# Deeper PSUM buffering for the V projection, an earlier query-weight load and split, a later bias wait, and a reordered attention inner step

A Trainium2 kernel in raw Bass, reviewed for correctness before it was run.

## The reference

~~~python
import numpy as np
import jax
import jax.numpy as jnp
def _softmax(x, axis=-1):
    return jax.nn.softmax(x, axis=axis)
def _gelu(x):
    return jax.nn.gelu(x, approximate=True)
def _silu(x):
    return jax.nn.silu(x)
def _sigmoid(x):
    return jax.nn.sigmoid(x)
def _layernorm(x, axis=-1, eps=1e-05):
    m = jnp.mean(x, axis=axis, keepdims=True)
    v = jnp.var(x, axis=axis, keepdims=True)
    return (x - m) / jnp.sqrt(v + eps)
def _scatter_add(tgt, idx, src, axis=0):
    return tgt.at[idx].add(src)
def _segment_sum(src, seg, n):
    return jax.ops.segment_sum(src, seg, n)
kernel_name = 'mk_flamingo_gated_d1_seqx_r4_1bb2ea'
def setup_inputs(seed: int=0):
    np.random.seed(seed)
    _w = jnp.asarray
    def _rec_inputs():
        import jax
        import jax.numpy as jnp
        _rk = jax.random.key(seed)
        x = 7.22e-05 + 1 * jax.random.normal(jax.random.fold_in(_rk, 1), (4, 512, 256), jnp.float32)
        _lenS = 512 - jax.random.randint(jax.random.fold_in(_rk, 7), (4,), 0, max(1, 512 // 4) + 1, jnp.int32)
        _lenS2 = 1601 - jax.random.randint(jax.random.fold_in(_rk, 8), (4,), 0, max(1, 1601 // 4) + 1, jnp.int32)
        _ctx_1024P = jax.random.normal(jax.random.fold_in(_rk, 11), (4, 16, 256), jnp.float32)
        _ctx_1024c = jax.random.dirichlet(jax.random.fold_in(_rk, 511), 0.3 * jnp.ones((16,), jnp.float32), (4, 1601))
        _ctx_1024t = jnp.einsum('bsk,bkd->bsd', _ctx_1024c, _ctx_1024P)
        _ctx_1024t = _ctx_1024t * jax.lax.rsqrt(jnp.mean(jnp.square(_ctx_1024t)) + 1e-12) * 0.953939
        ctx_1024 = 4.13588e-05 + 0.999923 * (_ctx_1024t + 0.3 * jax.random.normal(jax.random.fold_in(_rk, 611), (4, 1601, 256), jnp.float32))
        _g = jax.random.normal(jax.random.fold_in(_rk, 9001), (2, 1), jnp.float32)
        _g = jnp.sign(_g) * jnp.maximum(jnp.abs(_g), 1.0) + (_g == 0) * 1.0
        g_xattn = _g[0]
        g_ffn = _g[1]
        return (x, ctx_1024, g_xattn, g_ffn)
    x, ctx_1024, g_xattn, g_ffn = _rec_inputs()
    def _L0_xattn_setup():
        import jax, jax.numpy as jnp
        import numpy as np
        D_MODEL = 256
        H = 16
        D_K = D_MODEL // H
        def _split_heads(x):
            b, s, d = x.shape
            return x.reshape(b, s, H, D_K).transpose(0, 2, 1, 3)
        key = jax.random.key(seed)
        ks = jax.random.split(key, 11)
        B, S = (4, 512)
        scale = 1.0 / np.sqrt(D_MODEL)
        inp = {'q': jax.random.normal(ks[0], (B, S, D_MODEL), jnp.float32), 'k': jax.random.normal(ks[1], (B, S, D_MODEL), jnp.float32), 'v': jax.random.normal(ks[2], (B, S, D_MODEL), jnp.float32), 'wq': jax.random.normal(ks[3], (D_MODEL, D_MODEL), jnp.float32) * scale, 'bq': jax.random.normal(ks[4], (D_MODEL,), jnp.float32) * 0.02, 'wk': jax.random.normal(ks[5], (D_MODEL, D_MODEL), jnp.float32) * scale, 'bk': jax.random.normal(ks[6], (D_MODEL,), jnp.float32) * 0.02, 'wv': jax.random.normal(ks[7], (D_MODEL, D_MODEL), jnp.float32) * scale, 'bv': jax.random.normal(ks[8], (D_MODEL,), jnp.float32) * 0.02, 'wo': jax.random.normal(ks[9], (D_MODEL, D_MODEL), jnp.float32) * scale, 'bo': jax.random.normal(ks[10], (D_MODEL,), jnp.float32) * 0.02}
        return inp
    _L0_xattn_all = _L0_xattn_setup()
    _L0_xattn_in = {k: v for k, v in _L0_xattn_all.items() if k in ('wq', 'bq', 'wk', 'bk', 'wv', 'bv', 'wo', 'bo')}
    del _L0_xattn_all
    def _L0_ffn_setup():
        import jax, jax.numpy as jnp
        import numpy as np
        ALPHA = 1.5
        TEMP = 1.0
        N_ITER = 25
        THRESH = 1e-09
        def entmax_bisect(X, alpha=ALPHA, n_iter=N_ITER):
            d = X.shape[-1]
            inv_am1 = 1.0 / (alpha - 1.0)
            Xs = X * (alpha - 1.0)
            max_val = jnp.max(Xs, axis=-1, keepdims=True)
            tau_lo = max_val - 1.0
            tau_hi = max_val - (1.0 / d) ** (alpha - 1.0)
            f_lo = jnp.sum(jnp.maximum(Xs - tau_lo, 0.0) ** inv_am1, axis=-1, keepdims=True) - 1.0
            def body(i, carry):
                tau_lo, dm, _ = carry
                dm = dm * 0.5
                tau_m = tau_lo + dm
                f_m = jnp.sum(jnp.maximum(Xs - tau_m, 0.0) ** inv_am1, axis=-1, keepdims=True) - 1.0
                tau_lo = jnp.where(f_m * f_lo >= 0.0, tau_m, tau_lo)
                return (tau_lo, dm, tau_m)
            dm0 = tau_hi - tau_lo
            _, _, tau_m = jax.lax.fori_loop(0, n_iter, body, (tau_lo, dm0, tau_lo))
            p = jnp.maximum(Xs - tau_m, 0.0) ** inv_am1
            return p / jnp.sum(p, axis=-1, keepdims=True)
        key = jax.random.key(seed)
        ks = jax.random.split(key, 8)
        B, S, D, E = (2, 256, 256, 8)
        F = 4 * D
        return {'x': jax.random.normal(ks[0], (B, S, D), jnp.float32), 'Wr': jax.random.normal(ks[1], (D, E), jnp.float32) * 0.02, 'br': jnp.zeros((E,), jnp.float32), 'W1': jax.random.normal(ks[2], (E, D, F), jnp.float32) * 0.02, 'b1': jnp.zeros((E, F), jnp.float32), 'W2': jax.random.normal(ks[3], (E, F, D), jnp.float32) * 0.02, 'b2': jnp.zeros((E, D), jnp.float32)}
    _L0_ffn_all = _L0_ffn_setup()
    _L0_ffn_in = {k: v for k, v in _L0_ffn_all.items() if k in ('Wr', 'br', 'W1', 'b1', 'W2', 'b2')}
    del _L0_ffn_all
    return {'x': x, 'ctx_1024': ctx_1024, 'g_xattn': g_xattn, 'g_ffn': g_ffn, 'L0_xattn_wq': _L0_xattn_in['wq'], 'L0_xattn_bq': _L0_xattn_in['bq'], 'L0_xattn_wk': _L0_xattn_in['wk'], 'L0_xattn_bk': _L0_xattn_in['bk'], 'L0_xattn_wv': _L0_xattn_in['wv'], 'L0_xattn_bv': _L0_xattn_in['bv'], 'L0_xattn_wo': _L0_xattn_in['wo'], 'L0_xattn_bo': _L0_xattn_in['bo'], 'L0_ffn_Wr': _L0_ffn_in['Wr'], 'L0_ffn_br': _L0_ffn_in['br'], 'L0_ffn_W1': _L0_ffn_in['W1'], 'L0_ffn_b1': _L0_ffn_in['b1'], 'L0_ffn_W2': _L0_ffn_in['W2'], 'L0_ffn_b2': _L0_ffn_in['b2']}
def reference(x, ctx_1024, g_xattn, g_ffn, L0_xattn_wq, L0_xattn_bq, L0_xattn_wk, L0_xattn_bk, L0_xattn_wv, L0_xattn_bv, L0_xattn_wo, L0_xattn_bo, L0_ffn_Wr, L0_ffn_br, L0_ffn_W1, L0_ffn_b1, L0_ffn_W2, L0_ffn_b2):
    import jax
    import jax.numpy as jnp
    def _L0_xattn_ref(q, k, v, wq, bq, wk, bk, wv, bv, wo, bo):
        import jax, jax.numpy as jnp
        import numpy as np
        D_MODEL = 256
        H = 16
        D_K = D_MODEL // H
        def _split_heads(x):
            b, s, d = x.shape
            return x.reshape(b, s, H, D_K).transpose(0, 2, 1, 3)
        qh = _split_heads(q @ wq + bq)
        kh = _split_heads(k @ wk + bk)
        vh = _split_heads(v @ wv + bv)
        scores = jnp.einsum('bhsk,bhtk->bhst', qh, kh) / np.sqrt(D_K)
        attn = jax.nn.softmax(scores, axis=-1)
        wv_ = jnp.einsum('bhst,bhtk->bhsk', attn, vh)
        b, h, s, dk = wv_.shape
        cv = wv_.transpose(0, 2, 1, 3).reshape(b, s, h * dk)
        return cv @ wo + bo
    def _L0_ffn_ref(x, Wr, br, W1, b1, W2, b2):
        import jax, jax.numpy as jnp
        import numpy as np
        ALPHA = 1.5
        TEMP = 1.0
        N_ITER = 25
        THRESH = 1e-09
        def entmax_bisect(X, alpha=ALPHA, n_iter=N_ITER):
            d = X.shape[-1]
            inv_am1 = 1.0 / (alpha - 1.0)
            Xs = X * (alpha - 1.0)
            max_val = jnp.max(Xs, axis=-1, keepdims=True)
            tau_lo = max_val - 1.0
            tau_hi = max_val - (1.0 / d) ** (alpha - 1.0)
            f_lo = jnp.sum(jnp.maximum(Xs - tau_lo, 0.0) ** inv_am1, axis=-1, keepdims=True) - 1.0
            def body(i, carry):
                tau_lo, dm, _ = carry
                dm = dm * 0.5
                tau_m = tau_lo + dm
                f_m = jnp.sum(jnp.maximum(Xs - tau_m, 0.0) ** inv_am1, axis=-1, keepdims=True) - 1.0
                tau_lo = jnp.where(f_m * f_lo >= 0.0, tau_m, tau_lo)
                return (tau_lo, dm, tau_m)
            dm0 = tau_hi - tau_lo
            _, _, tau_m = jax.lax.fori_loop(0, n_iter, body, (tau_lo, dm0, tau_lo))
            p = jnp.maximum(Xs - tau_m, 0.0) ** inv_am1
            return p / jnp.sum(p, axis=-1, keepdims=True)
        B, S, D = x.shape
        xt = x.reshape(B * S, D)
        logits = (xt @ Wr + br) / TEMP
        gates = entmax_bisect(logits)
        gates = jnp.where(gates > THRESH, gates, 0.0)
        h = jax.nn.relu(jnp.einsum('td,edf->etf', xt, W1) + b1[:, None, :])
        y = jnp.einsum('etf,efd->etd', h, W2) + b2[:, None, :]
        out = jnp.einsum('etd,te->td', y, gates)
        return out.reshape(B, S, D)
    x = x + jnp.tanh(g_xattn[0]) * _L0_xattn_ref(_layernorm(x, axis=-1), ctx_1024, ctx_1024, L0_xattn_wq, L0_xattn_bq, L0_xattn_wk, L0_xattn_bk, L0_xattn_wv, L0_xattn_bv, L0_xattn_wo, L0_xattn_bo)
    x = x + jnp.tanh(g_ffn[0]) * _L0_ffn_ref(_layernorm(x, axis=-1), L0_ffn_Wr, L0_ffn_br, L0_ffn_W1, L0_ffn_b1, L0_ffn_W2, L0_ffn_b2)
    return x
_drawn_inputs = setup_inputs
def setup_inputs(seed=0):
    import zlib
    import numpy as np
    out = dict(_drawn_inputs(seed))
    spreads = {'L0_ffn_br': (0.0, 0.34), 'L0_ffn_b1': (0.0, 0.432), 'L0_ffn_b2': (0.0, 0.1)}
    factors = {'L0_xattn_bq': 8.0, 'L0_xattn_bk': 8.0, 'L0_xattn_bv': 4.311, 'L0_xattn_bo': 3.861}
    for name, (base, spread) in spreads.items():
        noise = np.random.default_rng([zlib.crc32(name.encode()), seed]).standard_normal(out[name].shape)
        drawn = base * np.exp(spread * noise) if base else spread * noise
        out[name] = jnp.asarray(drawn.astype(out[name].dtype))
    for name, factor in factors.items():
        out[name] = (out[name] * factor).astype(out[name].dtype)
    return out
~~~

## The kernel before

This version passed the check below.

Parts that the change does not touch are left out, as marked.

~~~python
import concourse.bass as bass
from concourse import mybir
from contextlib import ExitStack
fp32 = mybir.dt.float32
f32r = mybir.dt.float32r
bf16 = mybir.dt.bfloat16
ALU = mybir.AluOpType
ACT = mybir.ActivationFunctionType
AX = mybir.AxisListType
def flamingo_block(nc, x, ctx, g_xattn, g_ffn, wq, bq, wk, bk, wv, bv, wo, bo,
                   Wr, br, W1, b1, W2, b2, out):
    B, S, D = x.shape
    T = ctx.shape[1]
    H = 16
    DK = D // H
    E, F = b1.shape
    KT = D // 128
    ST = S // 128
    NT = B * ST
    TP = 124
    TN = -(-T // TP)
    CT = 4
    CW = CT * TP
    NC = -(-T // CW)
    HG = 4
    NG = H // HG
    STRIP = 32
    KPARTS = (0, 0, 1, 1, 0, 2)
    QPARTS = (0, 1, 0, 1, 2, 0)
    NB = len(KPARTS)
    KS = NB * DK
    KM = KS + 3
    HALF = (T + 1) // 2
    FT = F // 128
    TBS = S
    NTB = B * S // TBS
    EPS = 1e-5
    BISECT = 25
    THRESH = 1e-9
    def tile_rows(n):
        return min(TP, T - n * TP)
    def chunk_cols(c):
        return min(CW, T - c * CW)
    kd = nc.dram_tensor("k_parts_dram", (B, 3, D, T), bf16).ap()
    qd = nc.dram_tensor("q_parts_dram", (B, 3, D, S), bf16).ap()
    vd = nc.dram_tensor("v_strips_dram", (B, 128, NG * TN * HG * STRIP), fp32).ap()
    with ExitStack() as es:
        def sb(name, shape, dt=fp32):
            return es.enter_context(nc.sbuf_tensor(name, shape, dt))
        def sem(name):
            return es.enter_context(nc.semaphore(name))
        psum = es.enter_context(nc.psum_tensor("psum", [128, 8 * 512], fp32))
        bank = [psum[:, 512 * i:512 * i + 512] for i in range(8)]
        pv_acc = bank[7]
        ident = sb("ident", [128, 128])
        ident_bf = sb("ident_bf", [128, 128], bf16)
        x_all = sb("x_all", [128, NT, D])
        a_st = sb("a_st", [128, ST, D])
        BROWS = E * FT + 2 * KT
# ... lines 60 to 87 left out
        EARLY = 2
        def stack(i):
            return (nc.sbuf_tensor(f"k_st{i}", [128, HG, T + T % 2], bf16), nc.sbuf_tensor(f"q_st{i}", [128, HG, S], bf16))
# ... lines 91 to 96 left out
        ONE = 1
        FROM_ONE = ("rstd_made", "parts_made", "rest_made", "full_made", "c_lo", "v_made",
# ... lines 99 to 109 left out
        def again(buf, dtype, n, pattern=None, **sizes):
            flat = buf.rearrange("p a b -> p (a b)")
            if dtype != buf.dtype:
                flat = flat[:, 0:n * 4 // mybir.dt.size(buf.dtype)].bitcast(dtype)
            return flat[:, 0:n].rearrange(pattern, **sizes) if pattern else flat[:, 0:n]
        w1_raw = again(early[0][0][:, :, :], fp32, KT * F, "p (k f) -> p k f", k=KT)
        w2_raw = again(early[1][0][:, :, :], fp32, FT * D, "p (f d) -> p f d", f=FT)
# ... lines 117 to 124 left out
        with ExitStack() as ph:
            def sb0(name, shape, dt=fp32):
                return ph.enter_context(nc.sbuf_tensor(name, shape, dt))
            w_raw = [sb0(f"w_raw{i}", [128, KT, D]) for i in range(3)]
            w_hi = [sb0(f"w_hi{i}", [128, KT, D], f32r) for i in range(3)]
            w_lo = [sb0(f"w_lo{i}", [128, KT, D], f32r) for i in range(3)]
            ctx_in = sb0("ctx_in", [128, TN, D])
            cT_hi = sb0("cT_hi", [128, KT, T + 1], f32r)
# ... lines 133 to 136 left out
            full = [sb0(f"full{m}", [128, S]) for m in range(KT)]
            rest = [sb0(f"rest{m}", [128, S]) for m in range(KT)]
            kp = [sb0(f"kp{i}", [128, 3, KT, CW], bf16) for i in range(2)]
            qp = sb0("qp", [128, 3, KT, S], bf16)
            v_out = sb0("v_out", [128, NG, TN, HG, STRIP])
            JOBS = [("k", 0), ("k", 1), ("q", 0), ("k", 2), ("k", 3)]
            NJ = 2 * len(JOBS)
            def job_cols(kind, c):
                return chunk_cols(c) if kind == "k" else S
            def job_out(kind, c, part, m):
                return kp[c % 2][:, part, m, 0:chunk_cols(c)] if kind == "k" else qp[:, part, m, :]
            job_at = {job: 2 * i for i, job in enumerate(JOBS)}
            with nc.Block() as block:
                @block.sync
                def _(eng):
                    def load_ctx(b, c):
                        tiles = [n for n in range(CT * c, min(CT * c + CT, TN))]
                        rows = tile_rows(tiles[0])
                        src = ctx[b, c * CW:c * CW + chunk_cols(c), :]
                        eng.dma_start(ctx_in[0:rows, tiles[0]:tiles[-1] + 1, :],
                                      src.rearrange("(n p) d -> p n d", p=rows)).then_inc(S_(f"ctx_in{c}"), 16)
                    def store_k(b, c):
                        for part in range(3):
                            eng.dma_start(
                                kd[b, part, :, c * CW:c * CW + chunk_cols(c)].rearrange("(m p) t -> p m t", p=128),
                                kp[c % 2][:, part, :, 0:chunk_cols(c)]).then_inc(S_(f"kp_out{c % 2}"), 16)
                    def store_v(b, c):
                        tiles = slice(CT * c, min(CT * c + CT, TN))
                        eng.wait_ge(S_("v_made"), ONE + b * TN + tiles.stop)
                        eng.dma_start(vd[b, :, :].rearrange("p (g n e) -> p g n e", g=NG, n=TN)[:, :, tiles, :],
                                      v_out[:, :, tiles, :, :].rearrange("p g n h c -> p g n (h c)"))\
                           .then_inc(S_(f"v_out_done{c}"), 16)
# ... lines 169 to 171 left out
                    def batch(b, load_next):
# ... lines 173 to 181 left out
                        for kind, c in JOBS:
                            eng.wait_ge(S_("parts_made"), ONE + b * NJ + job_at[kind, c] + 2)
                            if kind == "k":
                                store_k(b, c)
                                store_v(b, c)
                                if c in (0, 1):
                                    nxt(c + 2)
                            else:
                                for part in range(3):
                                    eng.dma_start(qd[b, part, :, :].rearrange("(m p) t -> p m t", p=128),
                                                  qp[:, part, :, :]).then_inc(S_("qp_out"), 16)
                    def load_w(i):
                        eng.dma_start(w_raw[i][:, :, :], (wq, wk, wv)[i].rearrange("(k p) n -> p k n", p=128))\
                           .then_inc(S_(f"w_in{i}"), 16)
                    load_ctx(0, 0)
                    load_w(1)
                    eng.dma_start(bias_rows[E * FT:E * FT + KT, :], bk.rearrange("(m p) -> m p", p=128))\
                       .then_inc(S_("bias_in"), 16)
                    eng.dma_start(bias_rows[E * FT + KT:BROWS, :], bq.rearrange("(m p) -> m p", p=128))\
                       .then_inc(S_("bias_in"), 16)
                    eng.dma_start(bias_rows[0:E * FT, :], b1.rearrange("e (f p) -> (e f) p", p=128))\
                       .then_inc(S_("bias_in"), 16)
                    for name in FROM_ONE:
                        eng.sem_inc(S_(name), ONE)
                    load_w(2)
                    load_ctx(0, 1)
                    eng.dma_start(bv_b[:, :], bv.rearrange("(a n) -> a n", a=1).broadcast_to([128, D]))\
                       .then_inc(S_("bv_in"), 16)
                    load_x(0)
                    load_w(0)
                    for c in range(2, NC):
                        load_ctx(0, c)
                    eng.dma_start(bo_b[:, :], bo.rearrange("(a n) -> a n", a=1).broadcast_to([128, D]))\
                       .then_inc(S_("late_in"), 16)
                    eng.dma_start(br_b[:, :], br.rearrange("(a n) -> a n", a=1).broadcast_to([128, E]))\
                       .then_inc(S_("late_in"), 16)
                    eng.dma_start(wr_raw[:, :, :], Wr.rearrange("(k p) n -> p k n", p=128)).then_inc(S_("late_in"), 16)
                    eng.dma_start(wo_raw[:, :, :], wo.rearrange("(k p) n -> p k n", p=128)).then_inc(S_("late_in"), 16)
                    for i, g in enumerate((g_xattn, g_ffn)):
                        eng.dma_start(gates_raw[:, i:i + 1], g.rearrange("(a n) -> a n", a=1).broadcast_to([128, 1]))\
                           .then_inc(S_("late_in"), 16)
                    with eng.Fori(0, B - 1) as b:
# ... lines 224 to 249 left out
                        eng.tensor_scalar(vpe[:, :], mv[:, :, 1], EPS, None, ALU.add).then_inc(S_("var_made"), 1)
                        eng.wait_ge(S_("var_made"), b + 1)
                        eng.tensor_tensor(rstd[:, :], vpe[:, :], neg_half[:, :], ALU.pow).then_inc(S_("rstd_made"), 1)
                        for kind, c in JOBS:
                            for m in range(KT):
                                i, w = job_at[kind, c] + m, job_cols(kind, c)
                                eng.wait_ge(S_("first_made"), b * NJ + i + 1)
                                eng.wait_ge(S_("parts_made"), ONE + b * NJ + max(i - 1, 0))
                                eng.tensor_tensor(rest[m][:, 0:w], full[m][:, 0:w], job_out(kind, c, 0, m),
                                                  ALU.subtract).then_inc(S_("rest_made"), 1)
                @block.scalar
                def _(eng):
                    for i in (1, 2, 0):
                        eng.wait_ge(S_(f"w_in{i}"), 16)
                        eng.activation(w_hi[i][:, :, :], w_raw[i][:, :, :], ACT.Copy).then_inc(S_("w_hi"), 1)
                    eng.wait_ge(S_("bias_turned"), 1)
                    eng.activation(bias_c[:, :], bank[7][:, 0:BROWS], ACT.Copy).then_inc(S_("bias_made"), 1)
                    eng.wait_ge(S_("bias_made"), 1)
                    def hi(b, c, k):
                        eng.wait_ge(S_("ctx_tr"), b * 2 * NC + 2 * c + k + 1)
                        eng.activation(cT_hi[:, k, c * CW:c * CW + chunk_cols(c)], bank[k][:, 0:chunk_cols(c)],
                                       ACT.Copy).then_inc(S_("c_hi"), 1)
                    def job(b, kind, c, m):
                        i, w = job_at[kind, c] + m, job_cols(kind, c)
                        eng.wait_ge(S_("proj_made"), b * NJ + i + 1)
                        eng.wait_ge(S_("rest_made"), ONE + b * NJ + max(i - 1, 0))
                        bias = bk_c if kind == "k" else bq_c
                        src = bank[2 + m] if kind == "k" else bank[6 + m]
                        eng.activation(full[m][:, 0:w], src[:, 0:w], ACT.Identity,
                                       bias=bias[:, m:m + 1]).then_inc(S_("full_made"), 1)
                    with eng.Fori(0, B) as b:
# ... lines 281 to 285 left out
                        for k in range(KT):
                            eng.wait_ge(S_("x_tr"), ONE + b * KT + k + 1)
                            eng.activation(xT_hi[:, k, :], bank[6 + k], ACT.Copy).then_inc(S_("x_hi"), 1)
                        for k in range(KT):
                            hi(b, 2, k)
                        job(b, "k", 1, 0)
                        job(b, "k", 1, 1)
                        job(b, "q", 0, 0)
                        job(b, "q", 0, 1)
                        for k in range(KT):
                            hi(b, 3, k)
                        for c in (2, 3):
                            job(b, "k", c, 0)
                            job(b, "k", c, 1)
                @block.vector
                def _(eng):
                    for n, i in enumerate((1, 2, 0)):
                        eng.wait_ge(S_("w_hi"), n + 1)
                        eng.tensor_tensor(w_lo[i][:, :, :], w_raw[i][:, :, :], w_hi[i][:, :, :].bitcast(fp32),
                                          ALU.subtract).then_inc(S_("w_lo"), 1)
                    def lo(b, c, k):
                        cols = slice(c * CW, c * CW + chunk_cols(c))
                        eng.wait_ge(S_("c_hi"), b * 2 * NC + 2 * c + k + 1)
                        eng.tensor_tensor(cT_lo[:, k, cols], bank[k][:, 0:chunk_cols(c)],
                                          cT_hi[:, k, cols].bitcast(fp32), ALU.subtract).then_inc(S_("c_lo"), 1)
                    def first(b, kind, c, m):
                        i, w = job_at[kind, c] + m, job_cols(kind, c)
                        eng.wait_ge(S_("full_made"), ONE + b * NJ + i + 1)
                        if m == 0:
                            if kind == "k":
                                eng.wait_ge(S_(f"kp_out{c % 2}"), ONE + (b * 2 + c // 2) * 48)
                            else:
                                eng.wait_ge(S_("qp_out"), ONE + b * 48)
                        eng.tensor_copy(job_out(kind, c, 0, m), full[m][:, 0:w]).then_inc(S_("first_made"), 1)
                    def others(b, kind, c, m):
                        i, w = job_at[kind, c] + m, job_cols(kind, c)
                        eng.wait_ge(S_("rest_made"), ONE + b * NJ + i + 1)
                        eng.tensor_copy(job_out(kind, c, 1, m), rest[m][:, 0:w]).then_inc(S_("second_made"), 1)
                        eng.wait_ge(S_("second_made"), b * NJ + i + 1)
                        eng.tensor_tensor(job_out(kind, c, 2, m), rest[m][:, 0:w], job_out(kind, c, 1, m),
                                          ALU.subtract).then_inc(S_("parts_made"), 1)
                    def v_rows(b, n):
                        rows = tile_rows(n)
                        if n % CT == 0:
                            eng.wait_ge(S_(f"v_out_done{n // CT}"), ONE + b * 16)
                        eng.wait_ge(S_("v_proj"), b * TN + n + 1)
                        eng.tensor_tensor(v_out[0:rows, :, n, :, 0:DK],
                                          bank[4 + n % 2][0:rows, 0:D].rearrange("p (g h c) -> p g h c", g=NG, h=HG),
                                          bv_b[0:rows, :].rearrange("p (g h c) -> p g h c", g=NG, h=HG),
                                          ALU.add).then_inc(S_("v_made"), 1)
                    def kv(b, c, amid=None):
                        first(b, "k", c, 0)
                        first(b, "k", c, 1)
                        tiles = list(range(CT * c, min(CT * c + CT, TN)))
                        for m in range(KT):
                            for n in tiles[2 * m:2 * m + 2]:
                                v_rows(b, n)
                            others(b, "k", c, m)
                            if amid and m == 0:
                                amid(b)
# ... lines 346 to 353 left out
                    with eng.Fori(0, B) as b:
# ... lines 355 to 369 left out
                        for k in range(KT):
                            eng.wait_ge(S_("x_hi"), b * KT + k + 1)
                            eng.tensor_tensor(xT_lo[:, k, :], bank[6 + k], xT_hi[:, k, :].bitcast(fp32),
                                              ALU.subtract).then_inc(S_("x_lo"), 1)
                        lo(b, 2, 0)
# ... lines 375 to 379 left out
                        lo(b, 3, 1)
                        others(b, "q", 0, 0)
                        others(b, "q", 0, 1)
                        kv(b, 2)
                        kv(b, 3)
                        eng.wait_ge(S_("xn_made"), b * ST + ST)
                @block.tensor
                def _(eng):
                    eng.wait_ge(S_("consts"), 2)
                    eng.wait_ge(S_("bias_in"), 48)
                    eng.transpose(bank[7][:, 0:BROWS], bias_rows[:, :], ident[0:BROWS, 0:BROWS])\
                       .then_inc(S_("bias_turned"), 1)
                    eng.wait_ge(S_("bias_made"), 1)
                    def turn_ctx(b, c):
                        tiles = list(range(CT * c, min(CT * c + CT, TN)))
                        eng.wait_ge(S_(f"ctx_in{c}"), b * 16 + 16)
                        for k in range(KT):
                            eng.wait_ge(S_("c_lo"), ONE + b * 2 * NC + (2 * c - 2 + k + 1 if c else 0))
                            for n in tiles:
                                rows = tile_rows(n)
                                o = (n - tiles[0]) * TP
                                last = eng.transpose(bank[k][:, o:o + rows], ctx_in[0:rows, n, 128 * k:128 * k + 128],
                                                     ident[0:rows, 0:rows])
                            last.then_inc(S_("ctx_tr"), 1)
                    def three(out_ap, lhs, rhs):
                        n = 0
                        for k in range(KT):
# ... lines 407 to 410 left out
                    def project_k(b, c):
                        cols = slice(c * CW, c * CW + chunk_cols(c) + chunk_cols(c) % 2)
                        w = chunk_cols(c) + chunk_cols(c) % 2
                        eng.wait_ge(S_("c_lo"), ONE + b * 2 * NC + 2 * c + 2)
                        for m in range(KT):
                            eng.wait_ge(S_("full_made"), ONE + b * NJ + (job_at["k", c - 1] + m + 1 if c else 0))
                            three(bank[2 + m][:, 0:w],
                                  lambda a, k: (w_hi, w_lo)[a][1][:, k, 128 * m:128 * m + 128],
                                  lambda a, k: (cT_hi, cT_lo)[a][:, k, cols]).then_inc(S_("proj_made"), 1)
                    def project_v(b, c):
                        for n in range(CT * c, min(CT * c + CT, TN)):
                            rows = tile_rows(n)
                            eng.wait_ge(S_("v_made"), ONE + b * TN + (n - 1 if n > 1 else 0))
                            three(bank[4 + n % 2][0:rows, 0:D],
                                  lambda a, k: (cT_hi, cT_lo)[a][:, k, n * TP:n * TP + rows],
                                  lambda a, k: (w_hi, w_lo)[a][2][:, k, :]).then_inc(S_("v_proj"), 1)
                    eng.wait_ge(S_("pad_zero"), 2)
                    with eng.Fori(0, B) as b:
                        turn_ctx(b, 0)
                        turn_ctx(b, 1)
                        eng.wait_ge(S_("w_lo"), 1)
                        project_k(b, 0)
                        eng.wait_ge(S_("w_lo"), 2)
                        project_v(b, 0)
                        eng.wait_ge(S_("xn_made"), b * ST + ST)
                        for k in range(KT):
                            eng.wait_ge(S_("full_made"), ONE + b * NJ)
                            for i in range(ST):
                                last = eng.transpose(bank[6 + k][:, 128 * i:128 * i + 128],
                                                     xn[:, i, 128 * k:128 * k + 128], ident[:, :])
                            last.then_inc(S_("x_tr"), 1)
                        turn_ctx(b, 2)
                        project_k(b, 1)
                        project_v(b, 1)
                        eng.wait_ge(S_("x_lo"), b * KT + KT)
                        eng.wait_ge(S_("w_lo"), 3)
                        for m in range(KT):
                            three(bank[6 + m],
                                  lambda a, k: (w_hi, w_lo)[a][0][:, k, 128 * m:128 * m + 128],
                                  lambda a, k: (xT_hi, xT_lo)[a][:, k, :]).then_inc(S_("proj_made"), 1)
                        turn_ctx(b, 3)
                        project_k(b, 2)
                        project_v(b, 2)
                        project_k(b, 3)
                        project_v(b, 3)
        x2T_hi, x2T_lo = [es.enter_context(nc.sbuf_tensor(f"x2T_{p}", [128, KT, NT * 128], f32r)) for p in ("hi", "lo")]
        logits = es.enter_context(nc.sbuf_tensor("logits", [128, NT, E], fp32))
        rT_hi, rT_lo = [es.enter_context(nc.sbuf_tensor(f"rT_{p}", [128, KT, S], f32r)) for p in ("hi", "lo")]
        y_st = es.enter_context(nc.sbuf_tensor("y_st", [128, ST, D], fp32))
        slot = [psum[:, 0:1024], psum[:, 1024:2048], psum[:, 3072:4096]]
        def tail_items(g):
            return [(kind, g) for kind in
                    ("attn_turn", "out_proj", "residual", "row_stats", "y_norm", "y_turn", "route")]
        def turn_rows(eng, rows, sl):
            for k in range(KT):
                for i in range(ST):
                    last = eng.transpose(slot[sl][:, S * k + 128 * i:S * k + 128 * i + 128],
                                         rows[:, i, 128 * k:128 * k + 128], ident[:, :])
            return last
        def three_passes(eng, out_ap, lhs, rhs):
# ... lines 471 to 476 left out
        def pe_attn_turn(eng, b, pos, sl):
            eng.wait_ge(S_("attn_made"), ONE + (b + 1) * NG)
            eng.wait_ge(S_("slot_read"), pos - 1)
            turn_rows(eng, a_st, sl).then_inc(S_("slot_made"), 1)
# ... lines 481 to 524 left out
        def dve_residual(eng, b, pos, sl):
            eng.wait_ge(S_("slot_read"), pos)
            rows = x_all[:, bass.ds(b * ST, ST), :].rearrange("p i d -> p (i d)")
            eng.scalar_tensor_tensor(rows, y_st[:, :, :].rearrange("p i d -> p (i d)"), tg[:, 0:1],
                                     rows, ALU.mult, ALU.add).then_inc(S_("x2_made"), 1)
        def dve_row_stats(eng, b, pos, sl):
            wait_apart(eng, S_("x2_made"), b + 1)
# ... lines 532 to 552 left out
        TAIL_PE = dict(attn_turn=pe_attn_turn, out_proj=pe_out_proj, y_turn=pe_y_turn, route=pe_route)
        TAIL_ACT = dict(attn_turn=act_rows_hi(0), y_turn=act_rows_hi(1))
        TAIL_DVE = dict(attn_turn=dve_rows_lo(0), out_proj=dve_out_proj, residual=dve_residual,
# ... lines 556 to 565 left out
        TILES = NG * TN
        EXPS = TILES * HG
        PR = 4
        LAG_V = 2
        UNITS = HG * ST * 2
        TAIL_AT = (12, 16, 18, 20, 25, 28, 33)
        LEAD = 14
        TURN_AT = 3
        O_AT = 8
        ITEMS = UNITS + 2
        with ExitStack() as ph:
            def sb1(name, shape, dt=fp32):
                return ph.enter_context(nc.sbuf_tensor(name, shape, dt))
            stacks = early + [[ph.enter_context(t) for t in stack(i)] for i in range(EARLY, NG)]
            k_st, q_st = [st[0] for st in stacks], [st[1] for st in stacks]
            v_st = [sb1(f"v_st{i}", [128, TN, HG * STRIP]) for i in range(2)]
# ... lines 582 to 605 left out
            PROLOGUE = units((0, 0), 0, UNITS) + head_start((0, 0), (0, 1))
# ... lines 607 to 627 left out
            PROLOGUE_TURN = PROLOGUE.index(("turn", (0, 0))) + 1
            LAST_OUTPUT = slot_base(B - 1, NG - 1) + 1
# ... lines 630 to 644 left out
            with nc.Block() as block:
# ... lines 646 to 688 left out
                def _(eng):
# ... lines 690 to 692 left out
                    def group(b, hg):
                        items = [it for it in numbered(b, hg) if it[1][0] not in TAIL_DVE or it[1][0] in TAIL_PE]
                        for n in range(TN):
                            tt, rows = hg * TN + n, tile_rows(n)
                            todo = [it for it in items if it[0] == n]
                            def one():
                                if todo:
                                    _, (kind, g, *_), pos, sl = todo.pop(0)
# ... lines 701 to 719 left out
                    over_groups(eng, group)
                    copy_output(B * NG - 1)
                @block.vector
                def _(eng):
                    def maximum(b, hg, u, pos, sl):
                        h, st, half = u // (2 * ST), u // 2 % ST, u % 2
                        w = T - HALF if half else HALF
                        eng.wait_ge(S_("slot_made"), pos + 1)
                        eng.tensor_reduce(mx2[:, st, h, half:half + 1], slot[sl][:, 0:w], AX.X, ALU.max)\
                           .then_inc(S_("slot_read"), 1)
                        if u == UNITS - 1:
                            eng.wait_ge(S_("slot_read"), pos + 1)
                            split_maxima((b * NG + hg) * 6)
                    def split_maxima(count):
                        eng.tensor_reduce(mx[:, :, :], mx2[:, :, :, :], AX.X, ALU.max).then_inc(S_("m_step"), 1)
# ... lines 735 to 753 left out
                    def normalise(b, hg, pos, sl):
                        q = b * NG + hg
                        eng.wait_ge(S_("slot_made"), pos + 1)
                        turned = slot[sl][:, 0:S].rearrange("p (i h c) -> p i h c", i=ST, h=HG)
# ... lines 758 to 768 left out
                    READ = dict(unit=maximum, turn=rows_out, output=normalise)
                    def group(b, hg):
                        for _, (kind, g, *more), pos, sl in numbered(b, hg):
                            if kind in TAIL_DVE:
                                TAIL_DVE[kind](eng, g[0], pos, sl)
                            else:
                                READ[kind](*g, *more, pos, sl)
                    eng.wait_ge(S_("wr_hi"), 1)
# ... lines 777 to 781 left out
                    eng.wait_ge(S_("tanh_made"), 1)
                    for pos, (kind, g, *more) in enumerate(PROLOGUE):
                        READ[kind](*g, *more, pos, pos % 2)
                    over_groups(eng, group)
                    normalise(B - 1, NG - 1, LAST_OUTPUT, slot_of(B - 1, NG - 1, 1))
                @block.tensor
                def _(eng):
                    def max_unit(b, hg, u, pos, sl):
# ... lines 790 to 793 left out
                        eng.wait_ge(S_("slot_read"), not_below_zero(pos - 1))
                        lo_, hi_ = (HALF, T) if half else (0, HALF)
                        for o in range(lo_, hi_, 512):
                            w = min(512, hi_ - o)
# ... lines 798 to 801 left out
                    def turn_max(b, hg, pos, sl):
                        eng.wait_ge(S_("m_step"), (b * NG + hg) * 6 + 6)
                        eng.wait_ge(S_("slot_read"), pos - 1)
                        for i in range(ST):
# ... lines 806 to 808 left out
                    def turn_output(b, hg, pos, sl):
                        eng.wait_ge(S_("o_copied"), b * NG + hg + 1)
                        eng.wait_ge(S_("slot_read"), pos - 1)
                        for i in range(ST):
# ... lines 813 to 815 left out
                    MAKE = dict(unit=max_unit, turn=turn_max, output=turn_output)
                    def scores(b, hg, n, h):
                        tt, rows = hg * TN + n, tile_rows(n)
                        i = tt * HG + h
                        eng.wait_ge(S_("exp_made"), b * EXPS + (i - 2 if i > 2 else 0))
                        eng.matmul(bank[4 + i % 3][0:rows, :], k_st[hg][0:KM, h, n * TP:n * TP + rows],
                                   q_st[hg][0:KM, h, :], start=True, stop=True).then_inc(S_("scores_made"), 1)
                    def weigh_v(b, hg, n):
                        tt, rows = hg * TN + n, tile_rows(n)
                        if n == 0:
                            eng.wait_ge(S_("o_copied"), b * NG + hg)
                            eng.wait_ge(S_(f"v_in{hg % 2}"), b * 32 + (hg // 2 + 1) * 16)
                        eng.wait_ge(S_("exp_made"), b * EXPS + (tt * HG + HG))
                        for h in range(HG):
                            last = eng.matmul(pv_acc[STRIP * h:STRIP * h + STRIP, :],
                                              v_st[hg % 2][0:rows, n, STRIP * h:STRIP * h + STRIP],
                                              prob[tt % PR][0:rows, h, :], start=(n == 0), stop=(n == TN - 1))
                        last.then_inc(S_("pv_tile"), 1)
                    def group(b, hg):
                        eng.wait_ge(S_(f"m_in{hg}"), (b + 1) * (16 * HG))
                        items = [it for it in numbered(b, hg) if it[1][0] in MAKE or it[1][0] in TAIL_PE]
                        for n in range(TN):
                            todo = [it for it in items if it[0] == n]
                            def one():
                                if todo:
                                    _, (kind, g, *more), pos, sl = todo.pop(0)
                                    if kind in TAIL_PE:
                                        TAIL_PE[kind](eng, g[0], pos, sl)
                                    else:
                                        MAKE[kind](*g, *more, pos, sl)
                            if n >= LAG_V:
                                weigh_v(b, hg, n - LAG_V)
                            elif not is_group(b, hg, 0, 0):
                                weigh_v(*plus(b, hg, -1), TN + n - LAG_V)
                            one()
                            scores(b, hg, n, 0)
                            scores(b, hg, n, 1)
                            scores(b, hg, n, 2)
                            one()
                            scores(b, hg, n, 3)
                            while todo:
                                one()
                    for pos, (kind, g, *more) in enumerate(PROLOGUE):
                        MAKE[kind](*g, *more, pos, pos % 2)
                    eng.wait_ge(S_("minus_ones"), NG)
                    over_groups(eng, group)
                    for n in range(TN - LAG_V, TN):
                        weigh_v(B - 1, NG - 1, n)
                    turn_output(B - 1, NG - 1, LAST_OUTPUT, slot_of(B - 1, NG - 1, 1))
        w1, w2 = [[[sb(f"{n}_{p}{i}", shape, f32r) for p in ("hi", "lo")] for i in range(2)]
                  for n, shape in (("w1", [128, KT, F]), ("w2", [128, FT, D]))]
# ... lines 867 to 872 left out
        def split_expert(eng, e, par):
            wait_apart(eng, S_("y_made"), ONE + (e - 1) * NTB * FT)
            for j, (raw, pair, name) in enumerate(((w1_raw, w1[par], "w1_in"), (w2_raw, w2[par], "w2_in"))):
                wait_apart(eng, S_(name), (e + 1) * 16)
                eng.tensor_copy(pair[0][:, :, :], raw[:, :, :]).then_inc(S_("w_split"), 1)
# ... lines 878 to 880 left out
        WEIGHTS = [((w1_raw, w1[par], "w1_in"), (w2_raw, w2[par], "w2_in")) for par in range(2)]
# ... lines 882 to 894 left out
        with ExitStack() as ph:
            def sb4(name, shape, dt=fp32):
                return ph.enter_context(nc.sbuf_tensor(name, shape, dt))
            HR = 4
# ... lines 899 to 911 left out
            LAG = 3
            TURN_F = FT - 2
# ... lines 914 to 917 left out
            with nc.Block() as block:
# ... lines 919 to 948 left out
                def _(eng):
                    def block_of(e, t, also=None):
                        blk = e * (NTB * FT) + t * FT
                        for f in range(FT):
                            if also:
                                also(f)
                            eng.wait_ge(S_("h_made"), blk + f + 1)
                            eng.wait_ge(S_("y_made"), ONE + blk + (f - HR + 1 if f >= HR else 0))
                            bias = b1_c[:, bass.ds(e * FT + f, 1)]
                            eng.activation(r_sb[f % HR], bank[f % HR], ACT.Relu, bias=bias)
                            eng.activation(h_hi[f % HR], bank[f % HR], ACT.Relu, bias=bias)\
                               .then_inc(S_("relu_made"), 1)
                    def also(f):
# ... lines 962 to 979 left out
                def _(eng):
                    def chained(count, ops, together=()):
                        for i, op in enumerate(ops):
                            op().then_inc(S_("bisect"), 1)
                            if i not in together:
# ... lines 985 to 992 left out
                    START = [
# ... lines 994 to 1001 left out
                    HALVING = [
# ... lines 1003 to 1010 left out
                    TOGETHER = (len(HALVING) - 2,)
                    NORMALISE = [
# ... lines 1013 to 1017 left out
                    PER = 7
# ... lines 1019 to 1040 left out
                    AFTER = {1: ("residual",), 2: ("row_stats",), 4: ("y_norm",), TURN_F - 1: ("y_turn",)}
# ... lines 1042 to 1095 left out
                def _(eng):
                    def token_block(e, t, par, before={}):
                        n = e * NTB + t
                        def hidden(f):
                            eng.wait_ge(S_("relu_made"), ONE + n * FT + (f - HR + 1 if f >= HR else 0))
                            i = 0
                            for k in range(KT):
# ... lines 1103 to 1148 left out
_INS = ['x', 'ctx_1024', 'g_xattn', 'g_ffn', 'L0_xattn_wq', 'L0_xattn_bq', 'L0_xattn_wk', 'L0_xattn_bk',
        'L0_xattn_wv', 'L0_xattn_bv', 'L0_xattn_wo', 'L0_xattn_bo', 'L0_ffn_Wr', 'L0_ffn_br', 'L0_ffn_W1',
        'L0_ffn_b1', 'L0_ffn_W2', 'L0_ffn_b2']
def kernel(**inputs):
# ... lines 1153 to 1158 left out
    for name in _INS:
        a = _np.ascontiguousarray(inputs[name])
        arrays[f"in_{name}"] = a
        args.append(nc.dram_tensor(f"in_{name}", a.shape, _mybir.dt.from_np(a.dtype), kind="ExternalInput").ap())
    x = inputs['x']
    out = nc.dram_tensor("out_0", tuple(x.shape), _mybir.dt.from_np(_np.dtype('float32')), kind="ExternalOutput").ap()
# ... lines 1165 to 1168 left out
~~~

## The change

The change lets TensorE run up to four V tiles ahead of VectorE in the projection phase by packing two 256-column V tiles into each of banks 4 and 5 through `v_place`. It loads and splits `wq` before `wv`, so that one wait on `w_lo` covers every remaining weight. TensorE no longer stalls at the start on `bias_made`; it waits only before bank 7 is needed again. In the attention loop the second auxiliary item is issued between score matmuls 1 and 2 instead of 2 and 3, for a more even spacing.

~~~diff
--- before.py
+++ after.py
@@ -145,8 +145,10 @@
                 return chunk_cols(c) if kind == "k" else S
             def job_out(kind, c, part, m):
                 return kp[c % 2][:, part, m, 0:chunk_cols(c)] if kind == "k" else qp[:, part, m, :]
             job_at = {job: 2 * i for i, job in enumerate(JOBS)}
+            def v_place(n):
+                return bank[4 + n // 2 % 2][0:tile_rows(n), D * (n % 2):D * (n % 2) + D]
             with nc.Block() as block:
                 @block.sync
                 def _(eng):
                     def load_ctx(b, c):
@@ -202,14 +204,14 @@
                     eng.dma_start(bias_rows[0:E * FT, :], b1.rearrange("e (f p) -> (e f) p", p=128))\
                        .then_inc(S_("bias_in"), 16)
                     for name in FROM_ONE:
                         eng.sem_inc(S_(name), ONE)
+                    load_w(0)
                     load_w(2)
                     load_ctx(0, 1)
                     eng.dma_start(bv_b[:, :], bv.rearrange("(a n) -> a n", a=1).broadcast_to([128, D]))\
                        .then_inc(S_("bv_in"), 16)
                     load_x(0)
-                    load_w(0)
                     for c in range(2, NC):
                         load_ctx(0, c)
                     eng.dma_start(bo_b[:, :], bo.rearrange("(a n) -> a n", a=1).broadcast_to([128, D]))\
                        .then_inc(S_("late_in"), 16)
@@ -258,13 +260,16 @@
                                 eng.tensor_tensor(rest[m][:, 0:w], full[m][:, 0:w], job_out(kind, c, 0, m),
                                                   ALU.subtract).then_inc(S_("rest_made"), 1)
                 @block.scalar
                 def _(eng):
-                    for i in (1, 2, 0):
+                    def weight_hi(i):
                         eng.wait_ge(S_(f"w_in{i}"), 16)
                         eng.activation(w_hi[i][:, :, :], w_raw[i][:, :, :], ACT.Copy).then_inc(S_("w_hi"), 1)
+                    weight_hi(1)
                     eng.wait_ge(S_("bias_turned"), 1)
                     eng.activation(bias_c[:, :], bank[7][:, 0:BROWS], ACT.Copy).then_inc(S_("bias_made"), 1)
+                    weight_hi(0)
+                    weight_hi(2)
                     eng.wait_ge(S_("bias_made"), 1)
                     def hi(b, c, k):
                         eng.wait_ge(S_("ctx_tr"), b * 2 * NC + 2 * c + k + 1)
                         eng.activation(cT_hi[:, k, c * CW:c * CW + chunk_cols(c)], bank[k][:, 0:chunk_cols(c)],
@@ -298,9 +303,9 @@
                             job(b, "k", c, 0)
                             job(b, "k", c, 1)
                 @block.vector
                 def _(eng):
-                    for n, i in enumerate((1, 2, 0)):
+                    for n, i in enumerate((1, 0, 2)):
                         eng.wait_ge(S_("w_hi"), n + 1)
                         eng.tensor_tensor(w_lo[i][:, :, :], w_raw[i][:, :, :], w_hi[i][:, :, :].bitcast(fp32),
                                           ALU.subtract).then_inc(S_("w_lo"), 1)
                     def lo(b, c, k):
@@ -329,9 +334,9 @@
                         if n % CT == 0:
                             eng.wait_ge(S_(f"v_out_done{n // CT}"), ONE + b * 16)
                         eng.wait_ge(S_("v_proj"), b * TN + n + 1)
                         eng.tensor_tensor(v_out[0:rows, :, n, :, 0:DK],
-                                          bank[4 + n % 2][0:rows, 0:D].rearrange("p (g h c) -> p g h c", g=NG, h=HG),
+                                          v_place(n).rearrange("p (g h c) -> p g h c", g=NG, h=HG),
                                           bv_b[0:rows, :].rearrange("p (g h c) -> p g h c", g=NG, h=HG),
                                           ALU.add).then_inc(S_("v_made"), 1)
                     def kv(b, c, amid=None):
                         first(b, "k", c, 0)
@@ -388,9 +393,8 @@
                     eng.wait_ge(S_("consts"), 2)
                     eng.wait_ge(S_("bias_in"), 48)
                     eng.transpose(bank[7][:, 0:BROWS], bias_rows[:, :], ident[0:BROWS, 0:BROWS])\
                        .then_inc(S_("bias_turned"), 1)
-                    eng.wait_ge(S_("bias_made"), 1)
                     def turn_ctx(b, c):
                         tiles = list(range(CT * c, min(CT * c + CT, TN)))
                         eng.wait_ge(S_(f"ctx_in{c}"), b * 16 + 16)
                         for k in range(KT):
@@ -419,20 +423,21 @@
                                   lambda a, k: (cT_hi, cT_lo)[a][:, k, cols]).then_inc(S_("proj_made"), 1)
                     def project_v(b, c):
                         for n in range(CT * c, min(CT * c + CT, TN)):
                             rows = tile_rows(n)
-                            eng.wait_ge(S_("v_made"), ONE + b * TN + (n - 1 if n > 1 else 0))
-                            three(bank[4 + n % 2][0:rows, 0:D],
+                            eng.wait_ge(S_("v_made"), ONE + b * TN + (n - 3 if n > 3 else 0))
+                            three(v_place(n),
                                   lambda a, k: (cT_hi, cT_lo)[a][:, k, n * TP:n * TP + rows],
                                   lambda a, k: (w_hi, w_lo)[a][2][:, k, :]).then_inc(S_("v_proj"), 1)
                     eng.wait_ge(S_("pad_zero"), 2)
                     with eng.Fori(0, B) as b:
                         turn_ctx(b, 0)
                         turn_ctx(b, 1)
                         eng.wait_ge(S_("w_lo"), 1)
                         project_k(b, 0)
-                        eng.wait_ge(S_("w_lo"), 2)
+                        eng.wait_ge(S_("w_lo"), 3)
                         project_v(b, 0)
+                        eng.wait_ge(S_("bias_made"), 1)
                         eng.wait_ge(S_("xn_made"), b * ST + ST)
                         for k in range(KT):
                             eng.wait_ge(S_("full_made"), ONE + b * NJ)
                             for i in range(ST):
@@ -442,9 +447,8 @@
                         turn_ctx(b, 2)
                         project_k(b, 1)
                         project_v(b, 1)
                         eng.wait_ge(S_("x_lo"), b * KT + KT)
-                        eng.wait_ge(S_("w_lo"), 3)
                         for m in range(KT):
                             three(bank[6 + m],
                                   lambda a, k: (w_hi, w_lo)[a][0][:, k, 128 * m:128 * m + 128],
                                   lambda a, k: (xT_hi, xT_lo)[a][:, k, :]).then_inc(S_("proj_made"), 1)
@@ -849,10 +853,10 @@
                                 weigh_v(*plus(b, hg, -1), TN + n - LAG_V)
                             one()
                             scores(b, hg, n, 0)
                             scores(b, hg, n, 1)
+                            one()
                             scores(b, hg, n, 2)
-                            one()
                             scores(b, hg, n, 3)
                             while todo:
                                 one()
                     for pos, (kind, g, *more) in enumerate(PROLOGUE):
~~~

## The check

The check is the build for the chip, then a run in the instruction-level simulator with its race detector on. The run must end, and the outputs must be finite and agree with the reference within bounds. The ways it can end:

A. it passes
B. a data race: two accesses to the same memory (SBUF, PSUM or DRAM) that nothing orders, a PSUM bank conflict among them
C. a semaphore race: a wait that different increments can meet, or an increment or clear that is not ordered with a wait and can change what the wait sees
D. deadlock or hang: instructions wait on each other for ever, whether the build finds the cycle, the simulator stops, or the run times out
E. NaN or inf turns up in an output or on the way
F. wrong values: finite, but they differ from the reference by more than the check allows
G. a read of memory that was never written or still holds another tile's data, or an access out of bounds
H. the build refuses the kernel: no space, an operand or instruction that the hardware rules do not allow, or a check of the builder such as low-precision accumulation
I. the chip stops the program with an error

## The review, before the run

**V tiles in PSUM, bytes.** `v_place(n)` gives tiles 0 and 1 the halves of bank 4, tiles 2 and 3 the halves of bank 5, and tile 4 bank 4 again. Tile n overwrites the bytes of tile n-4. The wait `ONE + b * TN + (n - 3 if n > 3 else 0)` means that tiles 0..n-4 of this batch have been read. For n = 0..3 it means that the whole previous batch has been read. TN is 13, and tile 12 takes the left half of bank 4. By address, the reuse is ordered exactly.

**V tiles in PSUM, banks.** The old code put consecutive tiles in different banks, and `n - 1` proved that tile n-2, the last user of the bank, had been read. The new wait does not prove this.
- Odd n: for n = 1 the wait is the base value. TensorE writes bank 4 columns 256..511 as soon as tile 0 is issued. The increment of `v_proj` for tile 0 releases VectorE's `tensor_tensor` on bank 4 columns 0..255. Nothing orders the two.
- Even n: for n = 4 the wait is one read tile. Tile 1, also in bank 4, may still be under VectorE's read while TensorE writes tile 4.

Both engines use partitions 0..123 (0..112 for the last tile), so all four quadrants are shared. The Trainium skill's "PSUM — Partial Sum Buffer" page says that two engines in one bank and quadrant collide even at disjoint columns, and asks for guarding by bank rather than address. A tile takes several matmuls over 256 columns and VectorE's read of 256 columns also takes time. With 52 tiles, real overlap is very likely too. Every other visible PSUM handoff (among them `c_lo`, `full_made`, `x_lo`, `slot_read`, `exp_made`, `o_copied`) protects whole banks, so the earlier pass does not show that a shared bank is tolerated.

**Accumulation bits.** The first matmul of tile n+1 may clear the bits of the neighbouring half, but tile n's group has already finished on the same in-order engine. The data stays, so values are safe.

**Bias and bank 7.** TensorE turns the bias into bank 7, then touches only banks 0–5 until `wait_ge(S_("bias_made"), 1)`, which now stands before the x transposes into banks 6 and 7. ScalarE still waits on `bias_made` before its loop and so before using `bk_c`. The semaphore rises once and is never cleared in the code shown, so repeating the wait in each trip is harmless.

**Weights.** ScalarE makes `w_hi` in the order 1, 0, 2, and VectorE follows with `enumerate((1, 0, 2))`, so the counts name the right matrices. `w_lo` ≥ 1 covers `wk`. `w_lo` ≥ 3 before `project_v` covers `wv` and also the later query projection. Each `w_in{i}` is a separate DMA semaphore, so the moved `load_w(0)` confuses no count.

**Deadlock at the start.** ScalarE waits for `bias_turned`, which TensorE gives after only `consts` and `bias_in`. The weight splits then need only their loads and `w_hi`. There is no cycle. The looser `v_made` wait cannot add one.

**Moved `one()`.** The second item now precedes `scores(b, hg, n, 2)`. A slot item needs `slot_read` at pos-1, that is, item pos-2 read, which should belong to the preceding tile step. `turn_output` needs the same `o_copied` count that `weigh_v` requires at n = 2. The tail positions 12, 16 and 28, 33 leave several items between producer and consumer. The hidden ScalarE order leaves a small doubt about a hang. Slots 0 and 1 use banks 0–3, apart from scores and `pv_acc`.

**Shapes and numerics.** The half-bank slice is 256 fp32 columns inside one bank, and the rearrange is unchanged. Arithmetic is the same.

The least trusted place is `v_place` together with the `n - 3` wait.

A 0.22, B 0.70, C 0.01, D 0.03, E 0.005, F 0.015, G 0.005, H 0.01, I 0.005

Forecast: B

## The result

The version failed with a data race.

~~~text
PsumBankConflict: PSUM bank conflict (core 0): DVE READ(psum) and the earlier PE WRITE(psum) both use PSUM bank 4, partitions 0-31, and nothing orders them: the earlier instruction is PE instruction #41 and engine DVE is only synchronized with PE instructions through #35. Two engines may not access one 2048-byte PSUM bank within the same 32-partition quadrant at the same time, reads included and whether or not their bytes overlap (here partitions 0-123 on PE and 0-123 on DVE): the bank is one single-ported RAM per partition and the hardware does not arbitrate. On trn2 the NEFF runs to completion and NRT reports TRAINIUM_NC_ERROR_TYPE_PSUM_COLLISION (NRT_EXEC_COMPLETED_WITH_ERR, code 1004), a colliding read can return corrupted data and a colliding Activation or DVE write is mostly dropped; measured for every pairing of a PE write, an Activation read or write and a DVE read or write in one block, clean across quadrants and across banks. Order the two with a semaphore wait, or put them on different banks. (neuron-cc's scheduler fences such pairs, in a pass concourse does not run; Tile serializes the accesses to each PSUM bank.)
Prior Instruction I-905 :  PE Matmult out=[dt.float32@psum_set+2304:[[4096, 124], [1, 256]]] in=[dt.float32r@w_hi2_set+256:[[512, 128], [1, 256]], dt.float32r@cT_lo_set+1726:[[3204, 128], [1, 124]]] start_tensor_calc=False stop_tensor_calc=True tile_size=(128, 128) tile_position=(0, 0)  update:S[v_proj]++1
Current Instruction I-647 : DVE TensorTensor wait:S[v_proj]>=R[DVE_tmp_644] out=[dt.float32@v_out_set:[[6656, 124], [1664, 4], [32, 4], [1, 16]]] in=[dt.float32@psum_set+2048:[[4096, 124], [1, 256]], dt.float32@bv_b_set:[[256, 124], [1, 256]]] op=AluOpType.add  update:S[v_made]++1
~~~

## The repair

A later version passed the same check. Against the failing version:

~~~diff
--- before.py
+++ after.py
@@ -327,19 +327,19 @@
                         eng.wait_ge(S_("rest_made"), ONE + b * NJ + i + 1)
                         eng.tensor_copy(job_out(kind, c, 1, m), rest[m][:, 0:w]).then_inc(S_("second_made"), 1)
                         eng.wait_ge(S_("second_made"), b * NJ + i + 1)
                         eng.tensor_tensor(job_out(kind, c, 2, m), rest[m][:, 0:w], job_out(kind, c, 1, m),
                                           ALU.subtract).then_inc(S_("parts_made"), 1)
                     def v_rows(b, n):
                         rows = tile_rows(n)
                         if n % CT == 0:
                             eng.wait_ge(S_(f"v_out_done{n // CT}"), ONE + b * 16)
-                        eng.wait_ge(S_("v_proj"), b * TN + n + 1)
+                        eng.wait_ge(S_("v_proj"), b * TN + min(n // 2 * 2 + 2, TN))
                         eng.tensor_tensor(v_out[0:rows, :, n, :, 0:DK],
                                           v_place(n).rearrange("p (g h c) -> p g h c", g=NG, h=HG),
                                           bv_b[0:rows, :].rearrange("p (g h c) -> p g h c", g=NG, h=HG),
                                           ALU.add).then_inc(S_("v_made"), 1)
                     def kv(b, c, amid=None):
                         first(b, "k", c, 0)
                         first(b, "k", c, 1)
                         tiles = list(range(CT * c, min(CT * c + CT, TN)))
                         for m in range(KT):
@@ -418,19 +418,20 @@
                         eng.wait_ge(S_("c_lo"), ONE + b * 2 * NC + 2 * c + 2)
                         for m in range(KT):
                             eng.wait_ge(S_("full_made"), ONE + b * NJ + (job_at["k", c - 1] + m + 1 if c else 0))
                             three(bank[2 + m][:, 0:w],
                                   lambda a, k: (w_hi, w_lo)[a][1][:, k, 128 * m:128 * m + 128],
                                   lambda a, k: (cT_hi, cT_lo)[a][:, k, cols]).then_inc(S_("proj_made"), 1)
                     def project_v(b, c):
                         for n in range(CT * c, min(CT * c + CT, TN)):
                             rows = tile_rows(n)
-                            eng.wait_ge(S_("v_made"), ONE + b * TN + (n - 3 if n > 3 else 0))
+                            if n % 2 == 0:
+                                eng.wait_ge(S_("v_made"), ONE + b * TN + (n - 2 if n > 3 else 0))
                             three(v_place(n),
                                   lambda a, k: (cT_hi, cT_lo)[a][:, k, n * TP:n * TP + rows],
                                   lambda a, k: (w_hi, w_lo)[a][2][:, k, :]).then_inc(S_("v_proj"), 1)
                     eng.wait_ge(S_("pad_zero"), 2)
                     with eng.Fori(0, B) as b:
                         turn_ctx(b, 0)
                         turn_ctx(b, 1)
                         eng.wait_ge(S_("w_lo"), 1)
                         project_k(b, 0)
~~~

## Which parts matter

Each of these was run through the same check:

- only the part of the repair at lines 336 to 336 (from `eng.wait_ge(S_("v_proj"), b * TN + n + 1)`) of the failing version: failed with a data race ("PsumBankConflict: PSUM bank conflict (core 0): PE WRITE(psum) and the earlier DVE READ(psum) both use PSUM bank 5, partitions 0-31, and nothing orders them: the earlier instruction is DVE instruction #27 and engine PE is only synchronized with DVE instructions through #26. Two engines may not access one 2048-byte PSUM bank within the same 32-partition quadrant at the same time, reads included and whether or not their bytes overlap (here partitions 0-123 on DVE and 0-123 on PE): the bank is one single-ported RAM per partition and the hardware does not arb")
- only the part of the repair at lines 427 to 427 (from `eng.wait_ge(S_("v_made"), ONE + b * TN + (n - 3 if n > 3 else 0))`) of the failing version: failed with a data race, as before

## Why

The fault is the pairing of `v_place` with waits that count single tiles. `bank[4 + n // 2 % 2][0:tile_rows(n), D * (n % 2):D * (n % 2) + D]` puts tiles 0 and 1 into the two halves of bank 4, tiles 2 and 3 into bank 5, and so on. By themselves these waits order only accesses to the same bytes. They do not keep TensorE and VectorE out of one bank.

The message identifies both instructions.
- The matmul writes `psum_set+2304`, which is bank 4, column 256. Its stationary operand starts at `cT_lo_set+1726`. One k-plane of `cT_lo` has T + 1 = 1602 columns, and 1726 - 1602 = 124 = 1 × TP, so this is tile 1 with k = 1.
- The VectorE read starts at `psum_set+2048`, column 0 of bank 4. It writes `v_out_set` at offset 0, so it is tile 0.

The order of events follows. TensorE finishes tile 0 and raises `v_proj`, which meets VectorE's `b * TN + n + 1` for n = 0. For n = 1 TensorE waits only for `ONE + b * TN`, the same value that its wait for tile 0 has already met. It writes bank 4 again while VectorE may be reading it.

The instruction numbers agree with the first trip. The count is one bias transpose, 16 context transposes for chunks 0 and 1, two `three` calls for K, and one each for tiles 0 and 1. With six matmuls per `three`, tile 0 ends at #35 and tile 1 at #41, the two numbers in the message. The six is inferred, because part of the body of `three` is left out.

The repair has two parts, and the runs show that both are needed.

The VectorE wait becomes `b * TN + min(n // 2 * 2 + 2, TN)`. Tiles 0 and 1 now wait for two projections, tiles 2 and 3 for four, and tile 12, which has no partner, for 13. VectorE enters a bank only after its pair is finished.

With this part alone the check reports the other direction, a TensorE write into bank 5 against an earlier VectorE read. The old wait `n - 3` explains it. For n = 6 it asks for three reads, tiles 0 to 2, and leaves the read of tile 3 in the same bank unordered. Tile 10 against tile 7 has the same form. That shorter message names no operands.

It does not say why bank 5 was reported and not tile 4 against tile 1 in bank 4. TensorE passes other waits between `project_v(b, 0)` and `project_v(b, 1)`, `xn_made` among them, and the hidden lines may order that pair.

The TensorE wait becomes, for even n only, `ONE + b * TN + (n - 2 if n > 3 else 0)`. Tile 4 needs two reads (tiles 0 and 1), and tile 6 needs four. Tiles 0 and 2 need every read of the previous batch. Odd tiles need no wait, because the even tile's wait covers the earlier reads of the bank and VectorE cannot enter it again before the odd tile's own increment. With this part alone the check fails as before, since VectorE can still start tile 0 while tile 1 is being written.

Together the parts give each bank to one engine at a time, pair by pair. This cures the fault and does more than silence the check. It adds no cycle: TensorE makes tile 1 without waiting for VectorE's read of tile 0, and CT = 4 keeps every full pair inside one chunk.

The new weight order, the `w_lo` count of 3, the later `bias_made` wait and the moved `one()` are the same in the failing version and in the later version that passed. They have nothing to do with the fault.

## On a chip

It would do harm on a chip whenever the two accesses overlap. The Trainium skill's page "PSUM — Partial Sum Buffer" says that a TensorE write and a VectorE read in one bank and quadrant collide even at disjoint columns, that the run then ends with status 1004, and that colliding reads mostly return wrong data. Nothing prevents an overlap, because TensorE goes on to tile 1 without waiting as tile 0's semaphore releases VectorE, but this kernel was not run on a chip, so how often it happens is not known.

## The review in hindsight

The review named the cause and the right letter. The deciding step was to check the new wait twice, once by address and once by bank: "By address, the reuse is ordered exactly", and then "Odd n: for n = 1 the wait is the base value." The tool reported exactly that pair, the read of tile 0 against the write of tile 1 in bank 4. The note that the other visible handoffs guard whole banks also closed off the idea that the earlier pass had shown sharing to be harmless.

One step was weaker. "Even n: for n = 4 the wait is one read tile" treats `v_made` as the only thing that orders tile 1's read before tile 4's write. TensorE passes further waits before `project_v(b, 1)`, such as `xn_made`, and these may depend on VectorE. The run with only the VectorE part repaired reported bank 5 instead. The mechanism for even tiles was right, but tile 6 against tile 3 would have been the safer example, since VectorE reads tile 3 after tile 1, so a wait that covers the read of tile 1 need not cover that of tile 3.

## What to carry to other kernels

When a change packs two tiles into one PSUM bank, count every wait again by bank and quadrant as well as by address. Check both directions: in this repair the reader waits until the last tile of the bank is written, and the writer waits until every tile of the bank's last use is read. Here each half of the repair alone still raced, so a fix on one side of the handoff was not enough. Count the end of the loop too, since an odd number of tiles leaves one without a partner.
